# A change to a kernel

A Trainium2 kernel in Tile for eight cores. Each change is traced through the code before it is run; then its result is given, and at the end why.

## The inputs

From the reference program:

~~~python
kernel_name = 'mk_seq_postln_d1_jaxref_r4_67778f'
~~~

The reference program's inputs, by name, type and shape, before any split over the cores:

~~~text
L0_attn_x: bfloat16 [8, 512, 256]
L0_attn_Wqkv: bfloat16 [256, 768]
L0_attn_Wo: bfloat16 [256, 256]
L0_attn_bo: bfloat16 [256]
L0_ffn_ln1_w: bfloat16 [256]
L0_ffn_ln1_b: bfloat16 [256]
L0_ffn_w_qkv: bfloat16 [256, 768]
L0_ffn_w_proj: bfloat16 [256, 256]
L0_ffn_ln2_w: bfloat16 [256]
L0_ffn_ln2_b: bfloat16 [256]
L0_ffn_gate_w: bfloat16 [256, 8]
L0_ffn_gate_b: bfloat16 [8]
L0_ffn_w1: bfloat16 [8, 256, 1024]
L0_ffn_w2: bfloat16 [8, 1024, 256]
~~~

## The kernel

This version passes the check below.

~~~python
import math
import numpy as np
import concourse.bass as bass
from concourse import mybir
A = mybir.ActivationFunctionType
ALU = mybir.AluOpType
AX = mybir.AxisListType
BF = mybir.dt.bfloat16
FP = mybir.dt.float16
F32 = mybir.dt.float32
I32 = mybir.dt.int32
T, D, H, HD, E, HID = 512, 256, 16, 16, 8, 1024
NT = T // 128
CORES = ("core_a", "core_b", "hbm")
def input_shard_spec():
    return {"L0_attn_x": (CORES, None, None)}
def _tables():
    half = HD // 2
    inv = 1.0 / 10000.0 ** (np.arange(half, dtype=np.float32) / np.float32(half))
    tok = np.arange(T, dtype=np.float32).reshape(128, NT).T.reshape(-1)
    ang = tok[None, :] * inv[:, None]
    c, s = np.cos(ang), np.sin(ang)
    ct = np.concatenate([c, c], 0)
    st = np.concatenate([-s, s], 0)
    return np.concatenate([np.tile(ct, (8, 1)), np.tile(st, (8, 1))], 1).astype(np.float32)
def kernel(tc, ins, outs):
    nc = tc.nc
    p = np.arange(128)
    blk = (p[:, None] // 16 == p[None, :] // 16).astype(np.float32)
    tri = (p[:, None] < p[None, :]).astype(np.float32)
    eye = np.eye(128, dtype=np.float32)
    mask = np.stack([(p // 16) % 2 == 0, (p // 16) % 2 == 1], 1).astype(np.float32)
    rev = np.tile(E - np.arange(E, dtype=np.float32), (128, 1))
    pj = p[:, None] + 128.0 * np.arange(4)[None, :]
    rope_d = nc.inline_tensor(_tables().astype(mybir.dt.np(BF)), name="rope_d")
    mats_d = nc.inline_tensor(np.concatenate([eye, blk, tri], 1).astype(mybir.dt.np(BF)), name="mats_d")
    eyef_d = nc.inline_tensor(np.concatenate([eye, mask, rev, pj], 1).astype(np.float32), name="eyef_d")
    iota_d = nc.inline_tensor(np.concatenate([np.tile(1.0 + np.arange(T), (128, 1)), eye], 1).astype(np.float16), name="iota_d")
    EPS = 1e-5
    with tc.sbuf_pool(name="w", bufs=1) as wp, tc.sbuf_pool(name="a", bufs=1) as ap, tc.sbuf_pool(name="r", bufs=3) as rp:
        x = wp.tile([128, NT, D], BF, name="x")
        xv = ins["L0_attn_x"][0].rearrange("(p t) d -> p t d", t=NT)
        nc.sync.dma_start(out=x[:, 0:2], in_=xv[:, 0:2])
        wqkv = wp.tile([128, 2, 3 * D], BF, name="wqkv")
        wv = ins["L0_attn_Wqkv"][:, :].rearrange("(k p) n -> p k n", p=128)
        nc.scalar.dma_start(out=wqkv[:, :, 0:512], in_=wv[:, :, 0:512])
        mats = wp.tile([128, 3, 128], BF, name="mats")
        nc.gpsimd.dma_start(out=mats[:], in_=mats_d[:].rearrange("p (a b) -> p a b", a=3))
        identb, blkones, trib = mats[:, 0, :], mats[:, 1, :], mats[:, 2, :]
        rope = wp.tile([128, 2, T], BF, name="rope")
        nc.scalar.dma_start(out=rope[:], in_=rope_d[:].rearrange("p (a b) -> p a b", a=2))
        nc.sync.dma_start(out=x[:, 2:4], in_=xv[:, 2:4])
        eyef = wp.tile([128, 142], F32, name="eyef")
        nc.gpsimd.dma_start(out=eyef[:], in_=eyef_d[:])
        identf, revc, pjc = eyef[:, 0:128], eyef[:, 130:138], eyef[:, 138:142]
        nc.sync.dma_start(out=wqkv[:, :, 512:768], in_=wv[:, :, 512:768])
        iotah = wp.tile([128, T + 128], FP, name="iotah")
        nc.sync.dma_start(out=iotah[:], in_=iota_d[:])
        iota, eyeh = iotah[:, 0:T], iotah[:, T:T + 128]
        wo = wp.tile([128, 2, D], BF, name="wo")
        nc.sync.dma_start(out=wo[:], in_=ins["L0_attn_Wo"][:, :].rearrange("(k p) n -> p k n", p=128))
        bo = wp.tile([1, D], BF, name="bo")
        nc.sync.dma_start(out=bo[:], in_=ins["L0_attn_bo"][:].rearrange("(o n) -> o n", o=1))
        lnrow = wp.tile([8, 128], BF, name="lnrow")
        for i, n in enumerate(("ln1_w", "ln1_b", "ln2_w", "ln2_b")):
            nc.sync.dma_start(out=lnrow[2 * i:2 * i + 2, :], in_=ins["L0_ffn_" + n][:].rearrange("(k p) -> k p", p=128))
        wqkv2 = wp.tile([128, 2, 3 * D], BF, name="wqkv2")
        nc.sync.dma_start(out=wqkv2[:], in_=ins["L0_ffn_w_qkv"][:, :].rearrange("(k p) n -> p k n", p=128))
        wpj = wp.tile([128, 2, D], BF, name="wpj")
        nc.sync.dma_start(out=wpj[:], in_=ins["L0_ffn_w_proj"][:, :].rearrange("(k p) n -> p k n", p=128))
        gw = wp.tile([128, 2, E], BF, name="gw")
        nc.sync.dma_start(out=gw[:], in_=ins["L0_ffn_gate_w"][:, :].rearrange("(k p) n -> p k n", p=128))
        gb = wp.tile([1, E], BF, name="gb")
        nc.sync.dma_start(out=gb[:], in_=ins["L0_ffn_gate_b"][:].rearrange("(o n) -> o n", o=1))
        w1 = wp.tile([128, E, 2, HID], BF, name="w1")
        w2 = wp.tile([128, E, 8, D], BF, name="w2")
        for e in range(E):
            nc.sync.dma_start(out=w1[:, e], in_=ins["L0_ffn_w1"][e].rearrange("(k p) h -> p k h", p=128))
            nc.sync.dma_start(out=w2[:, e], in_=ins["L0_ffn_w2"][e].rearrange("(k p) h -> p k h", p=128))
        nc.scalar.preload_act_table_set("natural_log_exp_and_others")
        eps = wp.tile([128, 1], F32, name="eps")
        nc.vector.memset(eps[:], 1e-6)
        mhalf = wp.tile([128, 4], F32, name="mhalf")
        nc.gpsimd.memset(mhalf[:], -0.5)
        shift = wp.tile([128, 2], F32, name="shift")
        nc.vector.memset(shift[:, 0:1], 0.0)
        nc.vector.memset(shift[:, 1:2], -24.0)
        onesr = wp.tile([1, 128], BF, name="onesr")
        nc.vector.memset(onesr[:], 1.0)
        onesb = wp.tile([128, 128], BF, name="onesb")
        nc.gpsimd.memset(onesb[:], 1.0)
        onesh = wp.tile([128, 128], FP, name="onesh")
        nc.gpsimd.memset(onesh[:], 1.0)
        onesf = wp.tile([128, 128], F32, name="onesf")
        nc.gpsimd.memset(onesf[:], 1.0)
        onesm = wp.tile([128, 128], F32, name="onesm")
        nc.gpsimd.memset(onesm[:], 1.0 / D)
        one8 = wp.tile([128, E], F32, name="one8")
        nc.gpsimd.memset(one8[:], 1.0)
        cz = wp.tile([128, E + 1], F32, name="cz")
        nc.gpsimd.memset(cz[:], 0.0)
        vaug1, vaug2 = [], []
        for h in range(2):
            v_ = wp.tile([128, 2, H, 17], BF, name=f"vaug1_{h}")
            nc.gpsimd.memset(v_[:, :, :, 16:17], 1.0)
            vaug1.append(v_)
        for h in range(2):
            v_ = wp.tile([128, 2, H, 17], FP, name=f"vaug2_{h}")
            nc.gpsimd.memset(v_[:, :, :, 16:17], 1.0)
            vaug2.append(v_)
        wsw = wp.tile([128, 2, 2, 16, 2, 8], BF, name="wsw")
        wv4 = wqkv[:, :, 0:512].rearrange("p k (s h c i) -> p k s h c i", s=2, c=2, i=8)
        def swap(m, eng):
            hs = slice(8 * m, 8 * m + 8)
            for k in range(2):
                for c in range(2):
                    eng.tensor_copy(wsw[:, k, :, hs, c, :], wv4[:, k, :, hs, 1 - c, :])
        swap(0, nc.vector)
        swap(1, nc.gpsimd)
        wsw2 = wsw[:].rearrange("p k s h c i -> p k (s h c i)")
        rsum = ap.tile([128, 2, NT, H], F32, name="rsum")
        QUADS = [(m, par) for m in range(2) for par in range(2)]
        at_cm = tc.sbuf_pool(name="at", bufs=1)
        atp = at_cm.__enter__()
        x1 = atp.tile([128, NT, D], F32, name="x1")
        x2 = ap.tile([128, NT, D], F32, name="x2")
        x3 = ap.tile([128, NT, D], F32, name="x3")
        z2h = [ap.tile([128, 2, D], FP, name=f"z2h{h}") for h in range(2)]
        lnc = ap.tile([128, 8], F32, name="lnc")
        hT = [atp.tile([128, 2, 256], FP, name=f"hT{h}") for h in range(2)]
        xT = [atp.tile([128, 2, 256], BF, name=f"xT{h}") for h in range(2)]
        O1 = [atp.tile([128, 2, D], BF, name=f"O1_{h}") for h in range(2)]
        O2 = [atp.tile([128, 2, D], FP, name=f"O2_{h}") for h in range(2)]
        KT = [[atp.tile([128, 256], BF, name=f"k1_{m}{h}") for h in range(2)] for m in range(2)]
        QT = [[[atp.tile([128, 256], BF, name=f"q1_{m}{c}{h}") for h in range(2)] for c in range(2)] for m in range(2)]
        KT2 = [[atp.tile([128, 256], FP, name=f"k2_{m}{h}") for h in range(2)] for m in range(2)]
        QT2 = [[[atp.tile([128, 256], FP, name=f"q2_{m}{c}{h}") for h in range(2)] for c in range(2)] for m in range(2)]
        x1g = ap.tile([128, NT, E], F32, name="x1g")
        gpp = ap.tile([128, 2, E], F32, name="gpp")
        cbt = ap.tile([128, E], F32, name="cbt")
        wg = ap.tile([128, 2, 2, E], FP, name="wg")
        ohb = ap.tile([128, NT, E], BF, name="ohb")
        ps_cm = tc.psum_pool(name="ps", bufs=3)
        psp = ps_cm.__enter__()
        pm_cm = tc.psum_pool(name="pm", bufs=1)
        pmp = pm_cm.__enter__()
        def misc(shape, dt=F32):
            return pmp.tile(shape, dt, tag="m", name="m", bufs=1)
        def scores(KT, QT, ai, m, par, qh, kp):
            ss = [psp.tile([128, 2, 2, 256], F32, tag="s", name="s") for _ in range(2)]
            for kk in range(2):
                for g in range(4):
                    r = slice(32 * g, 32 * g + 32)
                    nc.tensor.matmul(ss[g // 2][:, g % 2, kk, :], KT[m][kp][r, kk * 128:(kk + 1) * 128], QT[m][par][qh][r, :], start=True, stop=True)
            out = []
            for u in range(2):
                P = atp.tile([128, 2, 2, 256], BF, tag="P", name="P", bufs=20)
                nc.scalar.activation(P[:], ss[u][:], A.Exp, scale=0.25, bias=shift[:, ai:ai + 1])
                out.append(P)
            return out
        def values(Ps, V, O, ai, m, par, qh):
            av = pmp.tile([128, 2, 4, 17], F32, tag="av", name="av", bufs=1)
            for tt in range(2):
                for g in range(4):
                    h = m * 8 + 2 * g + par
                    for kt in range(NT):
                        nc.tensor.matmul(av[:, tt, g, :], Ps[kt // 2][g // 2][:, g % 2, kt % 2, tt * 128:(tt + 1) * 128], V[kt // 2][:, kt % 2, h, :], start=(kt == 0), stop=(kt == NT - 1))
            den = rsum[:, ai].rearrange("p t (m c g) -> p t m c g", m=2, c=2)[:, 2 * qh:2 * qh + 2, m, par, :]
            nc.vector.tensor_copy(den, av[:, :, :, 16])
            rec = rp.tile([128, 2, 4], F32, tag="rec", name="rec")
            nc.vector.reciprocal(rec[:], av[:, :, :, 16])
            Ov = O[qh][:].rearrange("p t (m g c i) -> p t m g c i", m=2, c=2, i=16)
            for tt in range(2):
                nc.vector.tensor_tensor(Ov[:, tt, m, :, par, :], av[:, tt, :, 0:16], rec[:, tt, :].unsqueeze(2).to_broadcast([128, 4, 16]), ALU.mult)
        def rsqrt(outp, inp):
            nc.gpsimd.tensor_tensor(outp, inp, mhalf[:, 0:inp.shape[1]], ALU.pow)
        def stats(mv, src):
            st = rp.tile([128, 6], F32, tag="st", name="st")
            nc.vector.bn_stats(st[:], src)
            nc.vector.bn_aggr(mv, st[:])
        def norm(out, src, mv, r):
            nc.vector.tensor_scalar(out, src, mv, r, ALU.subtract, ALU.mult)
        def xtr(h):
            m_ = misc([128, 2, 2, 128], BF)
            for t in range(2):
                for k in range(2):
                    nc.tensor.transpose(m_[:, k, t, :], x[:, 2 * h + t, k * 128:(k + 1) * 128], identb)
            nc.vector.tensor_copy(xT[h][:, 0, :], m_[:, 0].rearrange("p a b -> p (a b)"))
            if h == 0:
                nc.scalar.copy(xT[h][:, 1, :], m_[:, 1].rearrange("p a b -> p (a b)"))
            else:
                nc.vector.tensor_copy(xT[h][:, 1, :], m_[:, 1].rearrange("p a b -> p (a b)"))
        def prep(m, h):
            first = m == 0 and h == 0
            ps = psp.tile([128, 2, 2, 256], F32, tag="s", name="s")
            for rt, w_ in enumerate((wqkv, wsw2)):
                for s_ in range(2):
                    off = (1 - s_) * 256 + m * 128
                    for k in range(2):
                        nc.tensor.matmul(ps[:, rt, s_, :], w_[:, k, off:off + 128], xT[h][:, k, :], start=(k == 0), stop=(k == 1))
            sq = rp.tile([128, 2, 256], BF, tag="sq", name="sq")
            if first:
                nc.scalar.activation(sq[:], ps[:, 0], A.Square)
            tt = rp.tile([128, 2, 2, 256], BF, tag="tt", name="tt")
            nc.vector.tensor_tensor(tt[:], ps[:], rope[:, :, h * 256:(h + 1) * 256].unsqueeze(2).to_broadcast([128, 2, 2, 256]), ALU.mult)
            q = rp.tile([128, 2, 256], BF, tag="q", name="q")
            nc.vector.tensor_tensor(q[:], tt[:, 0], tt[:, 1], ALU.add)
            if not first:
                nc.gpsimd.tensor_tensor(sq[:], q[:], q[:], ALU.mult)
            ms = misc([128, 2, 256])
            nc.tensor.matmul(ms[:].rearrange("p a b -> p (a b)"), blkones, sq[:].rearrange("p a b -> p (a b)"), start=True, stop=True)
            l = rp.tile([128, 2, 256], F32, tag="l", name="l")
            nc.scalar.activation(l[:], ms[:], A.Ln, bias=eps[:, 0:1])
            rr = rp.tile([128, 2, 256], BF, tag="rr", name="rr")
            nc.scalar.activation(rr[:], l[:], A.Exp, scale=-0.5)
            nc.vector.tensor_tensor(KT[m][h][:], q[:, 0], rr[:, 0], ALU.mult)
            for par in range(2):
                nc.vector.scalar_tensor_tensor(QT[m][par][h][:], q[:, 1], eyef[:, 128 + par:129 + par], rr[:, 1], ALU.mult, ALU.mult)
        def vproj():
            for h in range(2):
                mv_ = misc([128, 2, D])
                for t in range(2):
                    for k in range(2):
                        nc.tensor.matmul(mv_[:, t, :], xT[h][:, k, t * 128:(t + 1) * 128], wqkv[:, k, 512:768], start=(k == 0), stop=(k == 1))
                nc.vector.tensor_copy(vaug1[h][:, :, :, 0:16], mv_[:].rearrange("p t (h i) -> p t h i", h=H))
        def gate_prep():
            m_ = misc([128, 8], BF)
            nc.tensor.transpose(m_[:], lnrow[:], mats[0:8, 0, 0:8])
            nc.vector.tensor_copy(lnc[:], m_[:])
            gp = rp.tile([128, 2, E], F32, tag="gp", name="gp", bufs=1)
            gq = rp.tile([128, 2, E], F32, tag="gq", name="gq", bufs=1)
            for k in range(2):
                nc.vector.tensor_scalar(gp[:, k, :], gw[:, k, :], lnc[:, 4 + k:5 + k], None, ALU.mult)
                nc.vector.tensor_scalar(gq[:, k, :], gw[:, k, :], lnc[:, 6 + k:7 + k], None, ALU.mult)
            mg = misc([128, 2, E])
            for k in range(2):
                nc.tensor.matmul(mg[:, 0, :], onesm[:], gp[:, k, :], start=(k == 0), stop=(k == 1))
            for k in range(2):
                nc.tensor.matmul(mg[:, 1, :], onesf[:], gq[:, k, :], start=(k == 0), stop=False)
            nc.tensor.matmul(mg[:, 1, :], onesr[:], gb[:], start=False, stop=True)
            nc.vector.tensor_copy(cbt[:], mg[:, 1, :])
            for k in range(2):
                nc.vector.tensor_tensor(gpp[:, k, :], gp[:, k, :], mg[:, 0, :], ALU.subtract)
            mt = misc([128, 2, 2, 128], BF)
            for k in range(2):
                for c in range(2):
                    nc.tensor.transpose(mt[:, c, k, :], wpj[:, k, c * 128:(c + 1) * 128], identb)
            wt = rp.tile([128, 2, 2, 128], F32, tag="wt", name="wt", bufs=1)
            nc.vector.tensor_copy(wt[:], mt[:])
            mw = misc([128, 2, E])
            for k in range(2):
                for c in range(2):
                    nc.tensor.matmul(mw[:, k, :], wt[:, c, k, :], gpp[:, c, :], start=(c == 0), stop=(c == 1))
            nc.vector.tensor_copy(wg[:, 0], mw[:])
            nc.vector.tensor_tensor(wg[:, 1], mw[:], wg[:, 0], ALU.subtract)
        def post1(qh):
            t0 = 2 * qh
            mo = misc([128, 2, 2, 128], BF)
            for tt in range(2):
                for k in range(2):
                    nc.tensor.transpose(mo[:, k, tt, :], O1[qh][:, tt, k * 128:(k + 1) * 128], identb)
            oT = rp.tile([128, 2, 2, 128], BF, tag="oT", name="oT")
            nc.vector.tensor_copy(oT[:], mo[:])
            u = misc([128, 2, D])
            for tt in range(2):
                nc.tensor.matmul(u[:, tt, :], identb, x[:, t0 + tt, :], start=True, stop=False)
                nc.tensor.matmul(u[:, tt, :], onesr[:], bo[:], start=False, stop=False)
                for k in range(2):
                    nc.tensor.matmul(u[:, tt, :], oT[:, k, tt, :], wo[:, k, :], start=False, stop=(k == 1))
            mv = rp.tile([128, 2, 2], F32, tag="mv", name="mv")
            for tt in range(2):
                stats(mv[:, tt, :], u[:, tt, :])
            vv = rp.tile([128, 4], F32, tag="vv", name="vv")
            nc.gpsimd.tensor_scalar(vv[:, 0:2], mv[:, :, 1], 1.0 + EPS, EPS * EPS, ALU.mult, ALU.add)
            nc.gpsimd.tensor_scalar(vv[:, 2:4], mv[:, :, 1], EPS, None, ALU.add)
            rs = rp.tile([128, 4], F32, tag="rs", name="rs")
            rsqrt(rs[:], vv[:])
            z = rp.tile([128, 2, D], FP, tag="z", name="z")
            for tt in range(2):
                norm(z[:, tt, :], u[:, tt, :], mv[:, tt, 0:1], rs[:, tt:tt + 1])
            for tt in range(2):
                norm(x1[:, t0 + tt, :], u[:, tt, :], mv[:, tt, 0:1], rs[:, 2 + tt:3 + tt])
            mz = misc([128, 2, 2, 128], FP)
            for tt in range(2):
                for k in range(2):
                    nc.tensor.transpose(mz[:, k, tt, :], z[:, tt, k * 128:(k + 1) * 128], eyeh)
            for k in range(2):
                nc.vector.tensor_scalar(hT[qh][:, k, :], mz[:, k].rearrange("p a b -> p (a b)"), lnc[:, k:k + 1], lnc[:, 2 + k:3 + k], ALU.mult, ALU.add)
            for m in range(2):
                ps = misc([128, 2, 256])
                for s_ in range(2):
                    off = (1 - s_) * 256 + m * 128
                    for k in range(2):
                        nc.tensor.matmul(ps[:, s_, :], wqkv2[:, k, off:off + 128], hT[qh][:, k, :], start=(k == 0), stop=(k == 1))
                nc.vector.tensor_copy(KT2[m][qh][:], ps[:, 0, :])
                for par in range(2):
                    nc.vector.tensor_scalar(QT2[m][par][qh][:], ps[:, 1, :], eyef[:, 128 + par:129 + par], None, ALU.mult)
            mv_ = misc([128, 2, D])
            for tt in range(2):
                for k in range(2):
                    nc.tensor.matmul(mv_[:, tt, :], hT[qh][:, k, tt * 128:(tt + 1) * 128], wqkv2[:, k, 512:768], start=(k == 0), stop=(k == 1))
            nc.vector.tensor_copy(vaug2[qh][:, :, :, 0:16], mv_[:].rearrange("p t (h i) -> p t h i", h=H))
        def x1gate(qh):
            t0 = 2 * qh
            mx_ = misc([128, 2, 2, 128])
            for tt in range(2):
                for k in range(2):
                    nc.tensor.transpose(mx_[:, k, tt, :], x1[:, t0 + tt, k * 128:(k + 1) * 128], identf)
            xf = rp.tile([128, 2, 2, 128], F32, tag="xf", name="xf", bufs=1)
            nc.vector.tensor_copy(xf[:], mx_[:])
            ml = misc([128, 2, E])
            for tt in range(2):
                for k in range(2):
                    nc.tensor.matmul(ml[:, tt, :], xf[:, k, tt, :], gpp[:, k, :], start=(k == 0), stop=(k == 1))
            nc.vector.tensor_copy(x1g[:, t0:t0 + 2, :], ml[:])
        def post2(qh):
            t0 = 2 * qh
            mo = misc([128, 2, 2, 128], FP)
            for tt in range(2):
                for k in range(2):
                    nc.tensor.transpose(mo[:, k, tt, :], O2[qh][:, tt, k * 128:(k + 1) * 128], eyeh)
            oT = rp.tile([128, 2, 2, 128], FP, tag="oT2", name="oT2")
            nc.vector.tensor_copy(oT[:], mo[:])
            u = misc([128, 2, D])
            for tt in range(2):
                for k in range(2):
                    nc.tensor.matmul(u[:, tt, :], oT[:, k, tt, :], wpj[:, k, :], start=(k == 0), stop=(k == 1))
            lp = pmp.tile([128, 2, E], F32, tag="av", name="av", bufs=1)
            for tt in range(2):
                for i, (k, c) in enumerate(((0, 0), (1, 0), (0, 1), (1, 1))):
                    nc.tensor.matmul(lp[:, tt, :], oT[:, k, tt, :], wg[:, c, k, :], start=(i == 0), stop=(i == 3))
            nc.vector.tensor_tensor(x2[:, t0:t0 + 2, :], u[:], x1[:, t0:t0 + 2, :], ALU.add)
            mv = rp.tile([128, 2, 2], F32, tag="mv", name="mv")
            for tt in range(2):
                stats(mv[:, tt, :], x2[:, t0 + tt, :])
            vv = rp.tile([128, 4], F32, tag="vv", name="vv")
            nc.gpsimd.tensor_scalar(vv[:, 0:2], mv[:, :, 1], EPS, None, ALU.add)
            rs = rp.tile([128, 4], F32, tag="rs", name="rs")
            rsqrt(rs[:, 0:2], vv[:, 0:2])
            l1 = rp.tile([128, 2, E], F32, tag="l1", name="l1")
            nc.vector.tensor_tensor(l1[:], lp[:], x1g[:, t0:t0 + 2, :], ALU.add)
            lg = rp.tile([128, 2, E], F32, tag="lg", name="lg")
            for tt in range(2):
                nc.vector.scalar_tensor_tensor(lg[:, tt, :], l1[:, tt, :], rs[:, tt:tt + 1], cbt[:], ALU.mult, ALU.add)
            mx = rp.tile([128, 2], F32, tag="mx", name="mx")
            nc.vector.tensor_reduce(mx[:], lg[:], AX.X, ALU.max)
            oh = rp.tile([128, 2, E], F32, tag="oh", name="oh")
            for tt in range(2):
                nc.vector.scalar_tensor_tensor(oh[:, tt, :], lg[:, tt, :], mx[:, tt:tt + 1], revc, ALU.is_ge, ALU.mult)
            mi = rp.tile([128, 2], F32, tag="mi", name="mi")
            nc.vector.tensor_reduce(mi[:], oh[:], AX.X, ALU.max)
            nc.vector.tensor_tensor(ohb[:, t0:t0 + 2, :], revc.unsqueeze(1).to_broadcast([128, 2, E]), mi[:].unsqueeze(2).to_broadcast([128, 2, E]), ALU.is_equal)
            nc.gpsimd.tensor_tensor(x3[:, t0:t0 + 2, :], x2[:, t0:t0 + 2, :], x1[:, t0:t0 + 2, :], ALU.add)
            for tt in range(2):
                norm(z2h[qh][:, tt, :], x2[:, t0 + tt, :], mv[:, tt, 0:1], rs[:, tt:tt + 1])
        xtr(0)
        prep(0, 0)
        xtr(1)
        prep(0, 1)
        pend = None
        def run(KT, QT, V, O, ai, m, par, qh, first=None):
            nonlocal pend
            Ps = [first] if first is not None else []
            Ps += [scores(KT, QT, ai, m, par, qh, kp) for kp in range(len(Ps), 2)]
            if pend is not None:
                pend()
            pend = lambda: values(Ps, V, O, ai, m, par, qh)
        def flush():
            nonlocal pend
            pend()
            pend = None
        for i, (m, par) in enumerate(QUADS):
            run(KT, QT, vaug1, O1, 0, m, par, 0)
            if i == 0:
                prep(1, 0)
                prep(1, 1)
                vproj()
        for i, (m, par) in enumerate(QUADS):
            run(KT, QT, vaug1, O1, 0, m, par, 1)
            if i == 0:
                gate_prep()
                post1(0)
        flush()
        post1(1)
        P0 = [scores(KT2, QT2, 1, m, par, 0, 0) for m, par in QUADS]
        x1gate(0)
        x1gate(1)
        for i, (m, par) in enumerate(QUADS):
            run(KT2, QT2, vaug2, O2, 1, m, par, 0, P0[i])
        for i, (m, par) in enumerate(QUADS):
            run(KT2, QT2, vaug2, O2, 1, m, par, 1)
            if i == 0:
                post2(0)
        flush()
        post2(1)
        mc = misc([128, NT + 1, E])
        nc.tensor.matmul(mc[:, 0, :], trib, ohb[:, 0, :], start=True, stop=True)
        nc.tensor.matmul(mc[:, 1:5, :], onesb[:], ohb[:, 0:1, :].to_broadcast([128, 4, E]), start=True, stop=False)
        nc.tensor.matmul(mc[:, 2:5, :], onesb[:], ohb[:, 1:2, :].to_broadcast([128, 3, E]), start=False, stop=False)
        nc.tensor.matmul(mc[:, 1, :], trib, ohb[:, 1, :], start=False, stop=False)
        nc.tensor.matmul(mc[:, 3:5, :], onesb[:], ohb[:, 2:3, :].to_broadcast([128, 2, E]), start=False, stop=False)
        nc.tensor.matmul(mc[:, 4, :], onesb[:], ohb[:, 3, :], start=False, stop=False)
        nc.tensor.matmul(mc[:, 2, :], trib, ohb[:, 2, :], start=False, stop=False)
        nc.tensor.matmul(mc[:, 3, :], trib, ohb[:, 3, :], start=False, stop=True)
        cnt = ap.tile([1, E], I32, name="cnt")
        nc.vector.tensor_scalar(cnt[:], mc[0:1, NT, :], 1.0, None, ALU.max)
        posE = ap.tile([128, NT, E], F32, name="posE")
        nc.vector.scalar_tensor_tensor(posE[:], mc[:, 0:NT, :], 1.0, ohb[:], ALU.add, ALU.mult)
        nc.vector.tensor_copy(cz[:, 1:E + 1], mc[:, NT, :])
        pm_cm.__exit__(None, None, None)
        ps_cm.__exit__(None, None, None)
        at_cm.__exit__(None, None, None)
        mo_cm = tc.sbuf_pool(name="mo", bufs=1)
        mop = mo_cm.__enter__()
        def counts(eng, et):
            return nc.values_load_multi_w_load_instructions(cnt[0:1, :], engines=[et], min_val=1, max_val=T)[1]
        def shapes(eng, vals, dims, o=0):
            rs_ = [eng.shape_register(o + i) for i in range(E)]
            for i in range(0, E, 4):
                eng.move_shape(rs_[i:i + 4], [dims(v) for v in vals[i:i + 4]])
            return rs_
        ET = mybir.EngineType
        srP = shapes(nc.tensor, counts(nc.tensor, ET.PE), lambda v: [(1, v)])
        srA = shapes(nc.scalar, counts(nc.scalar, ET.Activation), lambda v: [(1, v), (T, 2)])
        cv = counts(nc.vector, ET.DVE)
        srV = shapes(nc.vector, cv, lambda v: [(1, v)])
        ys = mop.tile([128, 2, 2 * T], BF, name="ys")
        yts = [mop.tile([128, 2, T], BF, name=f"yt{i}") for i in range(2)]
        for i in range(2):
            nc.gpsimd.memset(yts[i][:], 0.0)
        obs = [mop.tile([128, 2, D], BF, name=f"ob{h}") for h in range(2)]
        PT = mop.tile([128, NT, T], BF, name="PT")
        p2_cm = tc.psum_pool(name="p2", bufs=1)
        pp = p2_cm.__enter__()
        er_cm = tc.sbuf_pool(name="er", bufs=2)
        er = er_cm.__enter__()
        hbs, xss, Pes = {}, {}, {}
        def onehot(e):
            Pe = er.tile([128, NT, T], BF, tag="Pe", name="Pe", bufs=3)
            for t in range(NT):
                nc.vector.tensor_scalar(Pe[:, t, :].shape_from_register(srV[e]), iota.shape_from_register(srV[e]), posE[:, t, e:e + 1], None, ALU.is_equal)
            Pes[e] = Pe
        def dispatch(e):
            xs = er.tile([128, 2, T], BF, tag="xs", name="xs")
            for k in range(2):
                xp = pp.tile([128, T], F32, tag="xp", name="xp", bufs=2)
                for t in range(NT):
                    nc.tensor.matmul(xp[:].shape_from_register(srP[e]), z2h[t // 2][:, t % 2, k * 128:(k + 1) * 128], Pes[e][:, t, :].shape_from_register(srP[e]), start=(t == 0), stop=(t == NT - 1))
                nc.vector.tensor_scalar(xs[:, k, :].shape_from_register(srV[e]), xp[:].shape_from_register(srV[e]), lnc[:, 4 + k:5 + k], lnc[:, 6 + k:7 + k], ALU.mult, ALU.add)
            xss[e] = xs
        def up(e):
            hb = er.tile([128, 8, T], BF, tag="hb", name="hb")
            for mp in range(4):
                hp = pp.tile([128, 2, T], F32, tag="hp", name="hp", bufs=2)
                for mi_ in range(2):
                    mt = 2 * mp + mi_
                    for k in range(2):
                        nc.tensor.matmul(hp[:, mi_, :].shape_from_register(srP[e]), w1[:, e, k, mt * 128:(mt + 1) * 128], xss[e][:, k, :].shape_from_register(srP[e]), start=(k == 0), stop=(k == 1))
                nc.scalar.activation(hb[:, 2 * mp:2 * mp + 2, :].shape_from_register(srA[e]), hp[:].shape_from_register(srA[e]), A.Gelu_apprx_tanh)
            hbs[e] = hb
        def down(e):
            for d in range(2):
                yp = pp.tile([128, T], F32, tag="yp", name="yp", bufs=2)
                for kh in range(8):
                    nc.tensor.matmul(yp[:].shape_from_register(srP[e]), w2[:, e, kh, d * 128:(d + 1) * 128], hbs[e][:, kh, :].shape_from_register(srP[e]), start=(kh == 0), stop=(kh == 7))
                nc.vector.tensor_copy(yts[e % 2][:, d, :].shape_from_register(srV[e]), yp[:].shape_from_register(srV[e]))
            nc.vector.tensor_copy(ys[:, :, bass.ds(bases[e], T)], yts[e % 2][:])
        onehot(0)
        dispatch(0)
        onehot(1)
        up(0)
        dispatch(1)
        onehot(2)
        base = ap.tile([128, E], F32, name="base")
        nc.vector.tensor_tensor_scan(base[:], one8[:], cz[:, 0:E], 0.0, ALU.mult, ALU.add)
        basei = ap.tile([1, E], I32, name="basei")
        nc.vector.tensor_copy(basei[:], base[0:1, :])
        bm1 = ap.tile([128, E], F32, name="bm1")
        nc.vector.tensor_scalar(bm1[:], base[:], -1.0, None, ALU.add)
        bases = nc.values_load_multi_w_load_instructions(basei[0:1, :], engines=[ET.DVE], min_val=0, max_val=T)[1]
        up(1)
        down(0)
        dispatch(2)
        onehot(3)
        sl8 = mop.tile([128, NT, E], F32, name="sl8")
        nc.vector.tensor_tensor(sl8[:], posE[:], bm1[:].unsqueeze(1).to_broadcast([128, NT, E]), ALU.add)
        nc.vector.tensor_tensor(sl8[:], sl8[:], ohb[:], ALU.mult)
        slot = mop.tile([128, NT], F32, name="slot")
        nc.vector.tensor_reduce(slot[:], sl8[:], AX.X, ALU.add)
        dg = mop.tile([128, NT, 128], FP, name="dg")
        for t in range(NT):
            nc.vector.tensor_scalar(dg[:, t, :], eyeh, slot[:, t:t + 1], None, ALU.mult)
        mb = pp.tile([128, T], F32, tag="xp", name="xp", bufs=2)
        nc.tensor.matmul(mb[:], onesh[:], dg[:].rearrange("p a b -> p (a b)"), start=True, stop=True)
        slb = mop.tile([128, T], FP, name="slb")
        nc.vector.tensor_copy(slb[:], mb[:])
        for j in range(NT):
            nc.vector.tensor_scalar(PT[:, j, :], slb[:], pjc[:, j:j + 1], None, ALU.is_equal)
        for e in range(2, E):
            up(e)
            if e + 1 < E:
                dispatch(e + 1)
                if e + 2 < E:
                    onehot(e + 2)
            down(e - 1)
        down(E - 1)
        er_cm.__exit__(None, None, None)
        p2_cm.__exit__(None, None, None)
        p3_cm = tc.psum_pool(name="p3", bufs=2)
        pp = p3_cm.__enter__()
        ev = [mop.tile([128, 8, 2 * D], BF, name=f"ev{h}") for h in range(2)]
        yy = [mop.tile([128, D], BF, name=f"yy{j}") for j in range(NT)]
        for j in range(NT):
            y = pp.tile([128, 2, 128], BF, tag="c", name="c")
            for d in range(2):
                nc.tensor.transpose(y[:, d, :], ys[:, d, j * 128:(j + 1) * 128], identb)
            nc.vector.tensor_copy(yy[j][:], y[:].rearrange("p a b -> p (a b)"))
        def combine(hf):
            c = pp.tile([128, 2, D], F32, tag="cc", name="cc")
            for tt in range(2):
                t = hf * 2 + tt
                for j in range(NT):
                    nc.tensor.matmul(c[:, tt, :], PT[:, j, t * 128:(t + 1) * 128], yy[j][:], start=(j == 0), stop=(j == NT - 1))
            u = rp.tile([128, 2, D], F32, tag="uf", name="uf", bufs=2)
            nc.vector.tensor_tensor(u[:], c[:], x3[:, 2 * hf:2 * hf + 2, :], ALU.add)
            mv = rp.tile([128, 2, 2], F32, tag="mv", name="mv")
            for tt in range(2):
                stats(mv[:, tt, :], u[:, tt, :])
            vv = rp.tile([128, 4], F32, tag="vv", name="vv")
            nc.gpsimd.tensor_scalar(vv[:, 0:2], mv[:, :, 1], EPS, None, ALU.add)
            rs = rp.tile([128, 4], F32, tag="rs", name="rs")
            rsqrt(rs[:, 0:2], vv[:, 0:2])
            for tt in range(2):
                norm(obs[hf][:, tt, :], u[:, tt, :], mv[:, tt, 0:1], rs[:, tt:tt + 1])
        ov = outs[0].rearrange("r (p t) d -> p r (t d)", t=NT)
        G8 = [list(range(8))]
        with tc.collective(replica_groups=G8, shared_outs=[ev[0][:], ev[1][:]], sems=2) as cc:
            incs = []
            for hf in range(2):
                combine(hf)
                incs.append(cc.remote_dma_broadcast_einops(ev[hf][:], obs[hf][:].rearrange("p t d -> p (t d)"), remote_sem=cc.sems[hf], repeat="R p f -> S p R f"))
            for hf in range(2):
                cc.wait_inc(cc.sems[hf], 16, acquire=[ev[hf][:]])
        for hf in range(2):
            for g in range(4):
                (nc.sync if g % 2 else nc.scalar).dma_start(out=ov[:, 2 * g:2 * g + 2, 512 * hf:512 * hf + 512], in_=ev[hf][:, 2 * g:2 * g + 2, :])
        p3_cm.__exit__(None, None, None)
        mo_cm.__exit__(None, None, None)
~~~

## The check

Each version is built for the chip and then run in the instruction-level simulator with its race detector on. The run must end, and the outputs must be finite and agree with the reference within bounds. A version can fail by a data race, a semaphore race, a deadlock, NaN or inf, wrong values, a read of memory that it has not written, or a refusal by the build. The simulator fills memory that was never written with NaN and refuses most reads of bytes that still belong to an earlier tile. Tile gives a tile its slot at its first write; tiles of one tag take their slots in the order in which the code first writes them, while other ready work may be reordered; a deadlock over slots is found when the kernel is built.

## Change 1, to the kernel above

~~~diff
--- before.py
+++ after.py
@@ -38,22 +38,23 @@
     iota_d = nc.inline_tensor(np.concatenate([np.tile(1.0 + np.arange(T), (128, 1)), eye], 1).astype(np.float16), name="iota_d")
     EPS = 1e-5
     with tc.sbuf_pool(name="w", bufs=1) as wp, tc.sbuf_pool(name="a", bufs=1) as ap, tc.sbuf_pool(name="r", bufs=3) as rp:
+        mats = wp.tile([128, 3, 128], BF, name="mats")
+        nc.sync.dma_start(out=mats[:, 0:2], in_=mats_d[:, 0:256].rearrange("p (a b) -> p a b", a=2))
         x = wp.tile([128, NT, D], BF, name="x")
         xv = ins["L0_attn_x"][0].rearrange("(p t) d -> p t d", t=NT)
-        nc.sync.dma_start(out=x[:, 0:2], in_=xv[:, 0:2])
+        nc.scalar.dma_start(out=x[:, 0:2], in_=xv[:, 0:2])
         wqkv = wp.tile([128, 2, 3 * D], BF, name="wqkv")
         wv = ins["L0_attn_Wqkv"][:, :].rearrange("(k p) n -> p k n", p=128)
-        nc.scalar.dma_start(out=wqkv[:, :, 0:512], in_=wv[:, :, 0:512])
-        mats = wp.tile([128, 3, 128], BF, name="mats")
-        nc.gpsimd.dma_start(out=mats[:], in_=mats_d[:].rearrange("p (a b) -> p a b", a=3))
+        nc.sync.dma_start(out=wqkv[:, :, 0:512], in_=wv[:, :, 0:512])
         identb, blkones, trib = mats[:, 0, :], mats[:, 1, :], mats[:, 2, :]
         rope = wp.tile([128, 2, T], BF, name="rope")
-        nc.scalar.dma_start(out=rope[:], in_=rope_d[:].rearrange("p (a b) -> p a b", a=2))
-        nc.sync.dma_start(out=x[:, 2:4], in_=xv[:, 2:4])
+        nc.scalar.dma_start(out=x[:, 2:4], in_=xv[:, 2:4])
+        nc.sync.dma_start(out=rope[:], in_=rope_d[:].rearrange("p (a b) -> p a b", a=2))
         eyef = wp.tile([128, 142], F32, name="eyef")
-        nc.gpsimd.dma_start(out=eyef[:], in_=eyef_d[:])
+        nc.scalar.dma_start(out=eyef[:], in_=eyef_d[:])
         identf, revc, pjc = eyef[:, 0:128], eyef[:, 130:138], eyef[:, 138:142]
         nc.sync.dma_start(out=wqkv[:, :, 512:768], in_=wv[:, :, 512:768])
+        nc.sync.dma_start(out=mats[:, 2], in_=mats_d[:, 256:384])
         iotah = wp.tile([128, T + 128], FP, name="iotah")
         nc.sync.dma_start(out=iotah[:], in_=iota_d[:])
         iota, eyeh = iotah[:, 0:T], iotah[:, T:T + 128]
@@ -82,9 +83,6 @@
         nc.vector.memset(eps[:], 1e-6)
         mhalf = wp.tile([128, 4], F32, name="mhalf")
         nc.gpsimd.memset(mhalf[:], -0.5)
-        shift = wp.tile([128, 2], F32, name="shift")
-        nc.vector.memset(shift[:, 0:1], 0.0)
-        nc.vector.memset(shift[:, 1:2], -24.0)
         onesr = wp.tile([1, 128], BF, name="onesr")
         nc.vector.memset(onesr[:], 1.0)
         onesb = wp.tile([128, 128], BF, name="onesb")
@@ -131,7 +129,8 @@
         xT = [atp.tile([128, 2, 256], BF, name=f"xT{h}") for h in range(2)]
         O1 = [atp.tile([128, 2, D], BF, name=f"O1_{h}") for h in range(2)]
         O2 = [atp.tile([128, 2, D], FP, name=f"O2_{h}") for h in range(2)]
-        KT = [[atp.tile([128, 256], BF, name=f"k1_{m}{h}") for h in range(2)] for m in range(2)]
+        KQ = [[atp.tile([128, 2, 256], BF, name=f"k1_{m}{h}") for h in range(2)] for m in range(2)]
+        KT = [[KQ[m][h][:, 0] for h in range(2)] for m in range(2)]
         QT = [[[atp.tile([128, 256], BF, name=f"q1_{m}{c}{h}") for h in range(2)] for c in range(2)] for m in range(2)]
         KT2 = [[atp.tile([128, 256], FP, name=f"k2_{m}{h}") for h in range(2)] for m in range(2)]
         QT2 = [[[atp.tile([128, 256], FP, name=f"q2_{m}{c}{h}") for h in range(2)] for c in range(2)] for m in range(2)]
@@ -155,7 +154,7 @@
             out = []
             for u in range(2):
                 P = atp.tile([128, 2, 2, 256], BF, tag="P", name="P", bufs=20)
-                nc.scalar.activation(P[:], ss[u][:], A.Exp, scale=0.25, bias=shift[:, ai:ai + 1])
+                nc.scalar.activation(P[:], ss[u][:], A.Exp, scale=0.25)
                 out.append(P)
             return out
         def values(Ps, V, O, ai, m, par, qh):
@@ -180,32 +179,31 @@
             nc.vector.bn_aggr(mv, st[:])
         def norm(out, src, mv, r):
             nc.vector.tensor_scalar(out, src, mv, r, ALU.subtract, ALU.mult)
-        def xtr(h):
-            m_ = misc([128, 2, 2, 128], BF)
-            for t in range(2):
-                for k in range(2):
+        def one(tag, shape, dt=F32):
+            return (psp if tag == "s" else pmp).tile(shape, dt, tag=tag, name=tag, **({} if tag == "s" else {"bufs": 1}))
+        def xtr(h, tag):
+            m_ = one(tag, [128, 2, 2, 128], BF)
+            for k in range(2):
+                for t in range(2):
                     nc.tensor.transpose(m_[:, k, t, :], x[:, 2 * h + t, k * 128:(k + 1) * 128], identb)
-            nc.vector.tensor_copy(xT[h][:, 0, :], m_[:, 0].rearrange("p a b -> p (a b)"))
-            if h == 0:
-                nc.scalar.copy(xT[h][:, 1, :], m_[:, 1].rearrange("p a b -> p (a b)"))
-            else:
-                nc.vector.tensor_copy(xT[h][:, 1, :], m_[:, 1].rearrange("p a b -> p (a b)"))
-        def prep(m, h):
-            first = m == 0 and h == 0
-            ps = psp.tile([128, 2, 2, 256], F32, tag="s", name="s")
-            for rt, w_ in enumerate((wqkv, wsw2)):
+            nc.vector.tensor_copy(xT[h][:].rearrange("p a b -> p (a b)"), m_[:].rearrange("p k a b -> p (k a b)"))
+        def prep(m, h, ta, tb):
+            pA, pB = one(ta, [128, 2, 256]), one(tb, [128, 2, 256])
+            for ps, w_ in ((pA, wqkv), (pB, wsw2)):
                 for s_ in range(2):
                     off = (1 - s_) * 256 + m * 128
                     for k in range(2):
-                        nc.tensor.matmul(ps[:, rt, s_, :], w_[:, k, off:off + 128], xT[h][:, k, :], start=(k == 0), stop=(k == 1))
+                        nc.tensor.matmul(ps[:, s_, :], w_[:, k, off:off + 128], xT[h][:, k, :], start=(k == 0), stop=(k == 1))
+            rc = [rope[:, i, h * 256:(h + 1) * 256].unsqueeze(1).to_broadcast([128, 2, 256]) for i in range(2)]
             sq = rp.tile([128, 2, 256], BF, tag="sq", name="sq")
-            if first:
-                nc.scalar.activation(sq[:], ps[:, 0], A.Square)
+            if m == 0:
+                nc.scalar.activation(sq[:], pA[:], A.Square)
             tt = rp.tile([128, 2, 2, 256], BF, tag="tt", name="tt")
-            nc.vector.tensor_tensor(tt[:], ps[:], rope[:, :, h * 256:(h + 1) * 256].unsqueeze(2).to_broadcast([128, 2, 2, 256]), ALU.mult)
+            nc.vector.tensor_tensor(tt[:, 1], pB[:], rc[1], ALU.mult)
+            nc.vector.tensor_tensor(tt[:, 0], pA[:], rc[0], ALU.mult)
             q = rp.tile([128, 2, 256], BF, tag="q", name="q")
             nc.vector.tensor_tensor(q[:], tt[:, 0], tt[:, 1], ALU.add)
-            if not first:
+            if m == 1:
                 nc.gpsimd.tensor_tensor(sq[:], q[:], q[:], ALU.mult)
             ms = misc([128, 2, 256])
             nc.tensor.matmul(ms[:].rearrange("p a b -> p (a b)"), blkones, sq[:].rearrange("p a b -> p (a b)"), start=True, stop=True)
@@ -213,9 +211,10 @@
             nc.scalar.activation(l[:], ms[:], A.Ln, bias=eps[:, 0:1])
             rr = rp.tile([128, 2, 256], BF, tag="rr", name="rr")
             nc.scalar.activation(rr[:], l[:], A.Exp, scale=-0.5)
-            nc.vector.tensor_tensor(KT[m][h][:], q[:, 0], rr[:, 0], ALU.mult)
+            kq = KQ[m][h]
+            nc.vector.tensor_tensor(kq[:], q[:], rr[:], ALU.mult)
             for par in range(2):
-                nc.vector.scalar_tensor_tensor(QT[m][par][h][:], q[:, 1], eyef[:, 128 + par:129 + par], rr[:, 1], ALU.mult, ALU.mult)
+                nc.vector.tensor_scalar(QT[m][par][h][:], kq[:, 1], eyef[:, 128 + par:129 + par], None, ALU.mult)
         def vproj():
             for h in range(2):
                 mv_ = misc([128, 2, D])
@@ -224,9 +223,6 @@
                         nc.tensor.matmul(mv_[:, t, :], xT[h][:, k, t * 128:(t + 1) * 128], wqkv[:, k, 512:768], start=(k == 0), stop=(k == 1))
                 nc.vector.tensor_copy(vaug1[h][:, :, :, 0:16], mv_[:].rearrange("p t (h i) -> p t h i", h=H))
         def gate_prep():
-            m_ = misc([128, 8], BF)
-            nc.tensor.transpose(m_[:], lnrow[:], mats[0:8, 0, 0:8])
-            nc.vector.tensor_copy(lnc[:], m_[:])
             gp = rp.tile([128, 2, E], F32, tag="gp", name="gp", bufs=1)
             gq = rp.tile([128, 2, E], F32, tag="gq", name="gq", bufs=1)
             for k in range(2):
@@ -353,10 +349,10 @@
             nc.gpsimd.tensor_tensor(x3[:, t0:t0 + 2, :], x2[:, t0:t0 + 2, :], x1[:, t0:t0 + 2, :], ALU.add)
             for tt in range(2):
                 norm(z2h[qh][:, tt, :], x2[:, t0 + tt, :], mv[:, tt, 0:1], rs[:, tt:tt + 1])
-        xtr(0)
-        prep(0, 0)
-        xtr(1)
-        prep(0, 1)
+        xtr(0, "m")
+        prep(0, 0, "s", "s")
+        xtr(1, "av")
+        prep(0, 1, "s", "av")
         pend = None
         def run(KT, QT, V, O, ai, m, par, qh, first=None):
             nonlocal pend
@@ -372,24 +368,27 @@
         for i, (m, par) in enumerate(QUADS):
             run(KT, QT, vaug1, O1, 0, m, par, 0)
             if i == 0:
-                prep(1, 0)
-                prep(1, 1)
+                prep(1, 0, "m", "av")
+                prep(1, 1, "m", "av")
                 vproj()
+                m_ = misc([128, 8], BF)
+                nc.tensor.transpose(m_[:], lnrow[:], mats[0:8, 0, 0:8])
+                nc.vector.tensor_copy(lnc[:], m_[:])
         for i, (m, par) in enumerate(QUADS):
             run(KT, QT, vaug1, O1, 0, m, par, 1)
-            if i == 0:
+            if i == 2:
+                post1(0)
                 gate_prep()
-                post1(0)
         flush()
         post1(1)
         P0 = [scores(KT2, QT2, 1, m, par, 0, 0) for m, par in QUADS]
-        x1gate(0)
-        x1gate(1)
         for i, (m, par) in enumerate(QUADS):
             run(KT2, QT2, vaug2, O2, 1, m, par, 0, P0[i])
         for i, (m, par) in enumerate(QUADS):
             run(KT2, QT2, vaug2, O2, 1, m, par, 1)
-            if i == 0:
+            if i == 2:
+                x1gate(0)
+                x1gate(1)
                 post2(0)
         flush()
         post2(1)
~~~

### Trace

1. The hunks, in order.
   - Loads: `mats` becomes two sync DMAs (`0:2`, later `2`); both `x` halves and `eyef` go on scalar; `wqkv[:, :, 0:512]` and `rope` go on sync.
   - `shift` and its two memsets go.
   - `KQ` tiles `[128, 2, 256]` replace the `KT` tiles; `KT` becomes slices.
   - The score Exp loses `bias=shift[...]`.
   - `one(tag, ...)` is new; `xtr` takes tag "m" or "av" and uses one copy.
   - `prep` uses two one-bank tiles `pA`, `pB`, with Square on ScalarE for both m = 0 calls.
   - K and Q are normalised in one product, then Q is masked.
   - The `lnc` transpose moves out of `gate_prep` to after `vproj()`.
   - `post1(0)` and `gate_prep()` swap and move to i == 2; `x1gate` and `post2(0)` move to i == 2 of the second attention.

2. Are all bytes of `mats` written? `mats_d` has 384 columns. The first DMA takes 0:256 into slabs 0 and 1; the second takes 256:384 into `mats[:, 2]`, shape [128, 128] on both sides. `identb` and `blkones` lie in the first, `trib` in the second. No cast occurs, so HWDGE is legal by the Trainium skill's DMA page. The consumers are Tile-tracked, so the change of queues needs no order of its own.

3. PSUM space: "s" has 3 slots of 4 KiB (6 banks), "m" one bank, "av" one bank, total 8. `pA` and `pB` are 2×256×4 = 2048 bytes, one bank; the `xtr` tile is 1024 bytes in bf16. The maxima do not grow.

4. Can the single "m" slot close a cycle in `prep(1, 0, "m", "av")`? `pA` holds "m", and `ms = misc(...)` wants it later. The readers of `pA` are `tt[:, 0]` only, since `if m == 0` is false. `ms` is written by a matmul of `sq`, which comes from `q`, which comes from `tt`. So `pA` is released by work that precedes the first write of `ms`; no cycle. `pB` holds "av" and is read by `tt[:, 1]` alone.

5. First trips: `xtr(0, "m")` writes "m" and frees it by its copy. `prep(0, 0, "s", "s")` takes two of three "s" slots, then `ms` takes "m". `xtr(1, "av")` frees "av" by its copy, before `prep(0, 1, "s", "av")` writes `pB`, whose matmuls need that copy in `xT[1]`. The first `values`, also on "av", is called in the run at i = 1, after both m = 1 preps. No pending `values` has an open "av" tile when they are emitted.

6. Accumulation bits: in `pA`, s_ = 0 finishes k = 0, 1 before s_ = 1 starts. The PSUM page says a start clears the bits of the bank but not the data, so the finished half survives. ScalarE's Square and VectorE's product both read the bank of `pA`; that page warns that read against read also collides. The tile is one PSUM tile, and Tile serialises two engines on the same bank of a tensor, so that closes.

7. Rope arithmetic: formerly `tt[:, rt]` was `ps[:, rt]` times `rope[:, rt]` over both s_. Now `rc[0]` and `rc[1]` are [128, 2, 256] broadcasts over s_, paired with `pA` (wqkv) and `pB` (swapped). Same products. For m = 0, `sq` comes from `pA`, unrotated. Each pair (i, i+8) lies within one 16-partition block and rotation keeps its sum of squares, so `blkones` yields the same mean apart from rounding.

8. K and Q: `kq = q * rr`, slot 0 K and slot 1 Q (off = (1 - s_)·256, so s_ = 0 reads the K columns). Does the extra bf16 rounding in `kq[:, 1]` alter Q? The mask is 0 or 1, so the second product is exact; the result matches the single rounding before. `KT[m][kp][r, ...]` indexes an AP, [128, 256], with 32-row slices; the bytes are written by the `kq` product before the scores read them.

9. SBUF: `KQ` adds 4×512 = 2048 bytes. In bytes:
   - Pool "w": weights, tables and constants, 65,536 of it in `w1` and `w2`, in all about 89,540.
   - Pool "a": about 11,390.
   - Pool "r": eight tags of 10,240 together ×3 = 30,720, plus `wt`, `xf` and `uf` 8,192, plus small ones, about 39,980.
   - Pool "at": 12,288 (x1, hT, xT, O1, O2) + 4,096 + 4,096 + 2,048 + 4,096 + 40,960 = 67,584.

   The total is about 208,490. The SBUF page gives about 208 KiB = 212,992 usable. Padding small tiles to 32 bytes adds under 1 KiB. It fits with over 3 KiB left.

10. Does the moved `lnc` come before its readers? It is written after `vproj()` in the qh = 0 loop; `post1(0)` reads `lnc[:, k:k + 1]` in the next loop, and `gate_prep` reads columns 4 to 7 after it. `lnrow` is [8, 128], the identity [8, 8], the output [128, 8] bf16: legal and unit step.

11. `post1(0)` at i == 2 of the qh = 1 loop: the run at i = 0 called the last pending qh = 0 `values`, so `O1[0]` is whole. It produces `KT2[.][0]`, `QT2[.][.][0]`, `vaug2[0]` and `x1[:, 0:2]`, before `P0`. Its "m" chain is mo, u, mz, ps, ps, mv_; both norms of `u` precede `mz`, and `mz` needs `z`, so each slot is freed by earlier work.

12. `gate_prep` writes `gpp`, `cbt` and `wg`; the readers are `x1gate` and `post2`, both later. `x1gate(0)` and `x1gate(1)` write `x1g[:, 0:4]` before `post2(0)` reads 0:2. At i == 2, `O2[0]` has been complete since the run at i = 0. `lp` on "av" follows the `values` called at i = 2 and precedes the next. `post2(1)` reads `x1g[:, 2:4]`, written.

13. P slots: 20. `P0` holds 8 and each run adds 2 before `values` frees 4; the order of `scores` and `values` is unaltered, and neither waits on the moved blocks except through earlier writes. At `P0`, `flush()` has emitted the last first-attention `values`. No cycle.

14. The lost shift: the first attention had 0.0, so nothing alters. The second had exp(0.25·s − 24), now exp(0.25·s). Softmax divides by `av[:, :, :, 16]`, formed from the same P and the ones column, so the factor e^24 cancels. P is bf16 and `av`, `rec` fp32, so rounding is alike. Does it overflow? That needs 0.25·s above about 88, where the passing form allowed about 112. With hT about unit size and weights of spread 1/16, q and k are of order 1 and 0.25·s a few units. Weights of spread 1 would give hundreds and break the shifted form too. Only a narrow band of scales passes before and fails now; the printed lines omit the scale of `w_qkv`.

15. Does a changed rounding flip a routing argmax? Only `prep(0, 1)` has a new rounding path: `sq` from fp32 `pA` instead of bf16 `q`. It is no coarser than before and enters through a normaliser averaged over 16 elements.

16. Weighing: the orders, slots, banks and space all close by counted lines. The riskiest alteration is the unshifted Exp of the second attention; it closes arithmetically through the common denominator and leaves only the unlikely overflow band of step 14. Wrong values through routing rank second, and are slight. The forecast is a pass.

Verdict before the run: it passes the check (chance of passing: 83 in 100).

### Result

The version passed the check.

## Why change 1 passed

A near version read memory that it had not written, or went out of bounds:

~~~text
concourse.bass_interp.WorkerFailure: Worker process crashed during simulation: 1 (exit code 1), 2 (exit code 1), 3 (exit code 1), 4 (exit code 1), 5 (exit code 1), 6 (exit code 1), 7 (exit code 1), 8 (exit code 1)
Worker 1 raised RuntimeError: Attempt to read data for sbuf tensor lnc_198 (id: 41) accessed memory that's uninitialized
(The other workers' errors are in this exception's `raised`, and on stderr.)
~~~

From that version to this one:

~~~diff
--- before.py
+++ after.py
@@ -224,7 +224,4 @@
                 nc.vector.tensor_copy(vaug1[h][:, :, :, 0:16], mv_[:].rearrange("p t (h i) -> p t h i", h=H))
         def gate_prep():
-            m_ = misc([128, 8], BF)
-            nc.tensor.transpose(m_[:], lnrow[:], mats[0:8, 0, 0:8])
-            nc.vector.tensor_copy(lnc[:], m_[:])
             gp = rp.tile([128, 2, E], F32, tag="gp", name="gp", bufs=1)
             gq = rp.tile([128, 2, E], F32, tag="gq", name="gq", bufs=1)
@@ -375,4 +372,7 @@
                 prep(1, 1, "m", "av")
                 vproj()
+                m_ = misc([128, 8], BF)
+                nc.tensor.transpose(m_[:], lnrow[:], mats[0:8, 0, 0:8])
+                nc.vector.tensor_copy(lnc[:], m_[:])
         for i, (m, par) in enumerate(QUADS):
             run(KT, QT, vaug1, O1, 0, m, par, 1)
~~~

The place most likely to break is `lnc`. `post1(0)` reads `lnc[:, k:k + 1]` and `lnc[:, 2 + k:3 + k]` when it fills `hT`, and the only writer is `nc.vector.tensor_copy(lnc[:], m_[:])`.

In the passing kernel that copy stood inside `gate_prep()`, which was called just before `post1(0)`. Change 1 swaps the two calls, so `post1(0)` now comes first at i == 2. The copy keeps its place before the read because it was moved out, to follow `vproj()` in the qh = 0 loop. `gate_prep()` reads columns 4 to 7 later still.

The near version differs only in leaving the transpose and copy in `gate_prep()`. Its order was then `post1(0)`, read of `lnc`, then the write, and the message says that data of `lnc_198` "accessed memory that's uninitialized". The message names the tensor but no instruction; in the code only `post1(0)` reads `lnc` ahead of that late write, so it is the reader.

The deciding rule is that the simulator refuses a read like this one, by VectorE of an SBUF tile never written; it comes from the check and the message. Tile orders a read after writes that the code issues before it, and cannot supply a write that comes later. On a chip, that near version is not run.

The trace in hindsight. The forecast was right. Step 10 decided it, naming the moved `lnc` write and its first readers.

Step 3, "The maxima do not grow": "av" rises from 544 bytes (2×4×17×4) to 2048, still one bank.

Step 7, "the same mean": `blk` holds ones, so `blkones` gives the sum of sixteen squares and not their mean, and step 15's "averaged" is likewise a sum; the equality before and after the change still holds.

Step 13, "each run adds 2": true for the four qh = 0 runs given `P0[i]`; the qh = 1 runs add 4. The peak over both stays below 20.

Step 15, "Only `prep(0, 1)` has a new rounding path": the unshifted Exp also alters P's bf16 rounding, as e^24 is no power of two; step 14's "rounding is alike" holds in size only.

Step 14's judgement that overflow is unlikely rested on the unprinted scale of `w_qkv`. The pass settles overflow and routing for the test's inputs. The byte totals of step 9 recount correctly.

To carry over. When a change swaps two helper calls, list every tile that the former first helper wrote and the former second one reads, and check that each write still comes before its first read.
